# A change to a kernel

A Trainium2 kernel in raw Bass. Each change is traced through the code before it is run; then its result is given, and at the end why.

## The inputs

From the reference program:

~~~python
kernel_name = 'mk_seq_preln_d2_jaxref_r8_4417a1'
~~~

The reference program's inputs, by name, type and shape:

~~~text
L0_attn_x: float32 [2, 1024, 128]
L0_attn_ln1_g: float32 [2, 128]
L0_attn_ln1_b: float32 [2, 128]
L0_attn_ln2_g: float32 [2, 128]
L0_attn_ln2_b: float32 [2, 128]
L0_attn_wq: float32 [2, 128, 128]
L0_attn_bq: float32 [2, 128]
L0_attn_wk: float32 [2, 128, 128]
L0_attn_bk: float32 [2, 128]
L0_attn_wv: float32 [2, 128, 128]
L0_attn_bv: float32 [2, 128]
L0_attn_wo: float32 [2, 128, 128]
L0_attn_w1: float32 [2, 128, 512]
L0_attn_b1: float32 [2, 512]
L0_attn_w2: float32 [2, 512, 128]
L0_ffn_wqkv: float32 [2, 128, 1536]
L0_ffn_q_scale: float32 [2, 64]
L0_ffn_k_scale: float32 [2, 64]
L0_ffn_wo: float32 [2, 512, 128]
L0_ffn_ln_g: float32 [2, 128]
L0_ffn_ln_b: float32 [2, 128]
L0_ffn_w1: float32 [2, 128, 682]
L0_ffn_b1: float32 [2, 682]
L0_ffn_w2: float32 [2, 341, 128]
L0_ffn_b2: float32 [2, 128]
L1_attn_qkv_w: float32 [128, 384]
L1_attn_qkv_b: float32 [384]
L1_attn_rq_w: float32 [128, 32]
L1_attn_rq_b: float32 [32]
L1_attn_rkv_w: float32 [128, 64]
L1_attn_rkv_b: float32 [64]
L1_attn_rout_w: float32 [32, 128]
L1_attn_rout_b: float32 [128]
L1_attn_out_w: float32 [128, 128]
L1_attn_out_b: float32 [128]
L1_attn_gl_w: float32 [8, 1]
L1_attn_gr_w: float32 [8, 1]
L1_ffn_Wr: float32 [128, 64]
L1_ffn_br: float32 [64]
L1_ffn_Wup: float32 [64, 128, 32]
L1_ffn_bup: float32 [64, 32]
L1_ffn_Wgate: float32 [64, 128, 32]
L1_ffn_bgate: float32 [64, 32]
L1_ffn_Wdown: float32 [64, 32, 128]
L1_ffn_bdown: float32 [64, 128]
~~~

## The kernel

This version passes the check below. Parts that the changes do not touch are left out, as marked.

~~~python
from contextlib import ExitStack
import numpy as np
import concourse.bass as bass
from concourse import mybir
P = 128
T = 2048
SEQ = 1024
NB = T // SEQ
NT = T // P
TPS = SEQ // P
CH = 512
NCH = T // CH
# ... lines 13 to 15 left out
FFN_HID = int(P * 4 * 2 / 3)
# ... lines 17 to 19 left out
E = 64
EH = 32
GROUP = 64
NGRP = T // GROUP
BUDGET = NGRP * 16
EBLK = E * EH // P
# ... lines 26 to 33 left out
AX = mybir.AxisListType.X
ds = bass.ds
def build(nc, a, out):
    ctx = ExitStack()
    with ctx, nc.allow_non_contiguous_dma(reason="biases as columns, one element per partition"):
        def sb(name, shape, dt=F32, stack=ctx):
            return stack.enter_context(nc.sbuf_tensor(name, shape, dt))
        groups = {}
        def sems(phase, names, stack=ctx):
            if (phase, stack) not in groups:
                groups[phase, stack] = [stack.enter_context(nc.semaphore(f"{phase}_{n}")) for n in names.split()]
            return groups[phase, stack]
        def clear(group):
            nums = sorted(s.num for s in group)
            first = nums[0]
            for n, after in zip(nums, nums[1:] + [None]):
                if after != n + 1:
                    nc.gpsimd.sem_clear(range(first, n + 1))
                    first = after
        def chain(eng, sem, base=0):
            count = [0]
            def step(ins):
                count[0] += 1
                ins.then_inc(sem, 1)
                eng.wait_ge(sem, base + count[0])
            return step
        psb = ctx.enter_context(nc.psum_tensor("psb", [P, 8, CH], F32))
        X = sb("X", [P, T])
        H = sb("H", [P, T])
        XL = sb("XL", [P, T])
# ... lines 64 to 70 stand in the diff
            return slice(c * CH, (c + 1) * CH)
        loaded, turned, kept, made = sems("start", "loaded turned kept made")
        with ExitStack() as st:
            xtok = sb("xtok", [P, NT, P], stack=st)
            with nc.Block() as block:
                @block.sync
                def _(sp):
                    sp.dma_start(ident[:], a["c_ident"]).then_inc(loaded, 16)
                    sp.dma_start(xtok[:], a["L0_attn_x"].rearrange("b (n p) d -> p (b n) d", p=P)).then_inc(loaded, 16)
# ... lines 80 to 89 stand in the diff
                    for c in range(NCH):
                        dve.wait_ge(turned, c + 1)
                        dve.tensor_copy(X[:, cs(c)], bank[c]).then_inc(kept, 1)
                @block.tensor
                def _(pe):
                    pe.wait_ge(loaded, 32)
                    for c in range(NCH):
                        for j in range(4):
                            last = pe.transpose(psb[:, c, j * P:(j + 1) * P], xtok[:, 4 * c + j, :], ident[:])
                        last.then_inc(turned, 1)
            clear([loaded, turned, kept, made])
        def layer_norm(tag, src, dst, gain=None, bias=None, loads=None, shift=False, add=None):
# ... lines 102 to 105 left out
            with ExitStack() as st:
# ... lines 107 to 111 left out
                total = [0]
# ... lines 113 to 116 left out
                        def _(sp):
                            total[0] = loads(sp, loaded)
                            sp.wait_ge(loaded, total[0])
# ... lines 120 to 181 left out
                def _(pe):
                    for c in range(NCH):
                        for j, w in enumerate(weights):
                            last = pe.matmul(bank[c], w, sources[j][:, cs(c)], start=(j == 0), stop=(j == len(weights) - 1))
                        last.then_inc(summed, 1)
                @block.vector
                def _(dve):
                    for c in range(NCH):
                        dve.wait_ge(summed, c + 1)
                        dve.tensor_tensor(dst[:, cs(c)], dst[:, cs(c)], bank[c], ALU.add).then_inc(added, 1)
            clear(g)
        def full_attention(tag, Q, KH, KL, V, scale, result, bias):
            KB = SEQ // P
            units = [(n, h) for n in range(NT) for h in range(2)]
            NU = len(units)
# ... lines 197 to 199 left out
            with ExitStack() as st:
# ... lines 201 to 210 left out
                with nc.Block() as block:
# ... lines 212 to 262 left out
                    def _(dve):
# ... lines 264 to 280 left out
                        def put(n):
                            dve.wait_ge(mixed, n + 1)
                            dve.tensor_scalar(result[:, n * P:(n + 1) * P], psb[:, 6 + n % 2, 0:P], bias, None, ALU.add).then_inc(put_out, 1)
# ... lines 284 to 296 left out
                    def _(act):
                        def exp(u):
# ... lines 299 to 303 left out
                            act.activation(pr[:, u % NP, :], sview(u), ACT.Exp, bias=nm[:, u % 2:u % 2 + 1], scale=scale,
                                           accum_out=su[:, u % 2:u % 2 + 1]).then_inc(exped, 1)
# ... lines 306 to 317 left out
        def window_attention(tag, Q, K, V, VS, masks, prs, pt, scale):
# ... lines 319 to 324 left out
            with ExitStack() as st:
# ... lines 326 to 334 left out
                with nc.Block() as block:
# ... lines 336 to 343 left out
                    def _(pe):
                        def scores(n):
# ... lines 346 to 354 left out
                            for k in range(HW // 2):
                                for odd in range(2):
                                    for h in range(2):
# ... lines 358 to 360 left out
                                        last = pe.matmul(psb[64 * odd:64 * odd + 64, 2 * (n % 2) + h, k * P:(k + 1) * P], Q[r, j, q:q + 64],
                                                         K[r, j, o:o + P], start=False, stop=True, tile_position=(64 * h, 64 * odd),
                                                         skip_group_check=True)
# ... lines 364 to 415 left out
                        def put(n):
                            j = groups[n][2]
                            t = first_token(n)
                            dve.wait_ge(mixed, n + 1)
                            dve.tensor_copy(Q[:, j, t:t + CH], bank[6 + n % 2]).then_inc(normed, 1)
# ... lines 421 to 560 left out
                    def _(pool):
                        pool.memset(own, 0.0)
                        pool.memset(total, 0.0).then_inc(cleared, 1)
# ... lines 564 to 792 left out
        with ExitStack() as st:
# ... lines 794 to 822 left out
            def issue(sp, sem, parts):
                for d, s in parts:
                    sp.dma_start(d, s).then_inc(sem, 16)
                return 16 * len(parts)
            layer_norm("n3", X, H, add=H, loads=lambda sp, sem: issue(
                sp, sem, [(mask[:].bitcast(U16), a["c_window"].rearrange("p (v n) -> p v n", v=2))] + attention_weights(0)))
            with nc.Fori(0, LAYERS) as l:
# ... lines 830 to 987 left out
                with ExitStack() as sa, nc.Block() as block:
                    gl = sb("F_gl", [P, 2, CH], stack=sa)
                    hb = sb("F_hb", [P, 2, CH], stack=sa)
                    NJ = len(FFN_BLOCKS)
# ... lines 992 to 1037 left out
        HEADS, DH = 16, 8
        LH = 4
        LD = LH * DH
        with ExitStack() as st:
# ... lines 1042 to 1086 left out
                    def _(sp):
                        sp.dma_start(bits[:].bitcast(U16), a["c_bits"]).then_inc(loaded, 16)
                        sp.wait_ge(loaded, 16)
# ... lines 1090 to 1175 left out
                def _(sp):
                    sp.dma_start(lbits[:].bitcast(U16), a["c_lbits"]).then_inc(loaded, 16)
                    sp.dma_start(own[:], a["c_lown"].rearrange("p (o n) -> p o n", o=2)).then_inc(loaded, 16)
                @block.gpsimd
                def _(pool):
                    pool.memset(parts[:], 0.0).then_inc(emptied, 1)
# ... lines 1182 to 1292 left out
            with ExitStack() as sa, nc.Block() as block:
# ... lines 1294 to 1309 left out
                def _(dve):
# ... lines 1311 to 1323 left out
                    for c in range(NCH):
                        dve.wait_ge(out_rdy, c + 1)
                        dve.scalar_tensor_tensor(out=X[:, cs(c)], in0=bank[c], scalar=bout[:, 0:1], in1=X[:, cs(c)],
                                                 op0=ALU.add, op1=ALU.add).then_inc(added, 1)
                @block.scalar
                def _(act):
                    for c in range(NCH):
                        act.wait_ge(gate_rdy, c + 1)
                        act.activation(gt[:, cs(c)], bank[4 + c], ACT.Sigmoid).then_inc(gate, 1)
            clear(g)
        scratch = nc.dram_tensor("group_sums", [T], F32, kind="Internal").ap()
        BIG = 3e38
        PAIRS = EBLK // 2
# ... lines 1337 to 1346 stand in the diff
            def up_weights(b, o):
                return [(wu[:, o, :].rearrange("p (e h) -> p e h", h=EH), a["L1_ffn_Wup"][ds(4 * b, 4)].rearrange("e d h -> d e h")),
                        (wg[:, o, :].rearrange("p (e h) -> p e h", h=EH), a["L1_ffn_Wgate"][ds(4 * b, 4)].rearrange("e d h -> d e h")),
                        (bu[:, o:o + 1], a["L1_ffn_bup"].rearrange("e (h o) -> (e h) o", o=1)[ds(b * P, P), :]),
                        (bg[:, o:o + 1], a["L1_ffn_bgate"].rearrange("e (h o) -> (e h) o", o=1)[ds(b * P, P), :])]
            def down_weights(b, o):
                return [(wd[:, o, :], a["L1_ffn_Wdown"][ds(4 * b, 4)].rearrange("e h d -> (e h) d")),
                        (sel[:, o, :], a["c_select"][:, ds(b * P, P)])]
            def issue(sp, sem, parts):
                for d, s in parts:
                    sp.dma_start(d, s).then_inc(sem, 16)
# ... lines 1358 to 1374 stand in the diff
                while k:
                    half_steps.append((p, k))
# ... lines 1377 to 1383 stand in the diff
            def views(buf, p, k):
                if k == p:
                    v = buf.rearrange("p (b o k) -> p b o k", o=2, k=k)
                    return v[:, :, 0, :], v[:, :, 1, :], None
                v = buf.rearrange("p (b w) -> p b w", w=2 * p)
                m = v[:, :, k:2 * p - k].rearrange("p b (m o k) -> p b m o k", o=2, k=k)
                n = 2 * p // k
# ... lines 1391 to 1621 stand in the diff
                        for o in range(2):
                            sp.wait_ge(down_n, (2 * i + o - 1) * NCH)
# ... lines 1624 to 1631 stand in the diff
                    def pair(i, first):
                        for o in range(2):
                            for c in range(NCH):
                                u = (2 * i + o) * NCH + c
                                if c == 0:
                                    pe.wait_ge(picked, 2 * i + o + 1)
# ... lines 1638 to 1643 stand in the diff
                                    down(u - 1, NCH - 1, 1 - o)
                                if c == 0 and not first:
                                    pe.wait_ge(load[o], i * NL * 16)
                    pair(0, True)
                    with pe.Fori(1, PAIRS) as i:
# ... lines 1649 to 1651 left out
                def _(act):
                    def pair(i, first):
                        for o in range(2):
                            if not first:
                                act.wait_ge(load[o], i * NL * 16)
# ... lines 1657 to 1662 stand in the diff
                def _(dve):
                    def pair(i, first):
                        for o in range(2):
                            for c in range(NCH):
                                u = (2 * i + o) * NCH + c
                                dve.wait_ge(fs_rdy, u + 1)
                                if not (first and o == 0 and c < 2):
# ... lines 1670 to 1681 stand in the diff
            xtok = sb("ytok", [P, NT, P], stack=st)
            @block.tensor
            def _(pe):
                for c in range(NCH):
# ... lines 1686 to 1688 left out
                    last.then_inc(turned, 1)
            @block.vector
            def _(dve):
                for c in range(NCH):
                    dve.wait_ge(turned, c + 1)
                    dve.tensor_copy(xtok[:, 4 * c:4 * c + 4, :], bank[c].rearrange("p (j n) -> p j n", n=P)).then_inc(kept, 1)
# ... lines 1695 to 1701 left out
def constants():
# ... lines 1703 to 1707 left out
    first, second = np.tile(np.cos(rad), (1, 2)), np.tile(np.sin(rad), (1, 2))
# ... lines 1709 to 1744 left out
    l = np.arange(LAT)[None, :]
    parts += [np.where((g < 8) & (l >= 8 * t + g), f(NEG), f(0)) for t in range(TPS) for _ in range(2)]
    parts += [np.where((g < 12) & (g % 4 == 2 * o + np.arange(P)[None, :] // LAT), f(-1), f(0)) for o in range(2)]
    c["c_lbits"] = (np.concatenate(parts, 1).astype(f).view(np.uint32) >> 16).astype(np.uint16)
    c["c_lown"] = np.concatenate([np.arange(32)[None, :] // 8 == 2 * o + row // LAT for o in range(2)], 1).astype(f)
# ... lines 1750 to 1756 stand in the diff
        'L0_ffn_q_scale', 'L0_ffn_k_scale', 'L0_ffn_wo', 'L0_ffn_ln_g', 'L0_ffn_ln_b', 'L0_ffn_w1', 'L0_ffn_b1', 'L0_ffn_w2',
        'L0_ffn_b2', 'L1_attn_qkv_w', 'L1_attn_qkv_b', 'L1_attn_rq_w', 'L1_attn_rq_b', 'L1_attn_rkv_w', 'L1_attn_rkv_b',
        'L1_attn_rout_w', 'L1_attn_rout_b', 'L1_attn_out_w', 'L1_attn_out_b', 'L1_attn_gl_w', 'L1_attn_gr_w', 'L1_ffn_Wr',
# ... lines 1760 to 1777 left out
~~~

## The check

Each version is built for the chip and then run in the instruction-level simulator with its race detector on. The run must end, and the outputs must be finite and agree with the reference within bounds. A version can fail by a data race, a semaphore race, a deadlock, NaN or inf, wrong values, a read of memory that it has not written, or a refusal by the build. The simulator fills memory that was never written with NaN and refuses most reads of bytes that still belong to an earlier tile.

## Change 1, to the kernel above

~~~diff
--- before.py
+++ after.py
@@ -64,7 +64,6 @@
         ident = sb("ident", [P, P])
         identb = sb("identb", [P, P], BF16)
         ones_mean = sb("ones_mean", [P, P])
-        rowsel = sb("rowsel", [P, NCH, P])
         eps = sb("eps", [P, 1])
         bank = [psb[:, i, :] for i in range(8)]
         def cs(c):
@@ -80,10 +79,6 @@
                 @block.vector
                 def _(dve):
                     dve.memset(ones_mean[:], 1.0 / P)
-                    dve.memset(rowsel[:], 0.0).then_inc(made, 1)
-                    dve.wait_ge(made, 1)
-                    for c in range(NCH):
-                        dve.memset(rowsel[32 * c:32 * c + 1, c, :], 1.0)
                     dve.memset(eps[:], EPS).then_inc(made, 1)
                     dve.wait_ge(loaded, 32)
                     dve.tensor_copy(identb[:], ident[:]).then_inc(made, 1)
@@ -1337,10 +1332,11 @@
         with ExitStack() as st:
             wr = sb("M_wr", [P, E], stack=st)
             br = sb("M_br", [P, E], stack=st)
-            qi = sb("M_qi", [E, NGRP], stack=st)
+            qi = sb("M_qi", [P, 2, NT], stack=st)
             tri = sb("M_tri", [P, P], stack=st)
-            wu, wg = (sb(f"M_{n}", [P, 2, P], stack=st) for n in ("wu", "wg"))
-            bu, bg = (sb(f"M_{n}", [P, 2], stack=st) for n in ("bu", "bg"))
+            wu, wg = (sb(f"M_{n}", [P, 3, P], stack=st) for n in ("wu", "wg"))
+            bu, bg = (sb(f"M_{n}", [P, 3], stack=st) for n in ("bu", "bg"))
+            tiny = sb("M_tiny", [P, 1], stack=st)
             bd = sb("M_bd", [E, P], stack=st)
             wd = sb("M_wd", [P, 2, P], stack=st)
             sel = sb("M_sel", [P, 2, P], stack=st)
@@ -1358,17 +1354,16 @@
                 return 16 * len(parts)
             layer_norm("n6", X, XL, loads=lambda sp, sem: issue(
                 sp, sem, [(wr[:], a["L1_ffn_Wr"]), (br[:], a["L1_ffn_br"].rearrange("(o e) -> o e", o=1).broadcast_to([P, E])),
-                          (qi[:], a["c_ranks"]), (tri[:], a["c_before"])] + up_weights(0, 0) + up_weights(1, 1)))
+                          (qi[:], a["c_ranks"].rearrange("p (o n) -> p o n", o=2)), (tri[:], a["c_before"])] + up_weights(0, 0) + up_weights(1, 1)))
             hall = sb("M_hall", [P, EBLK * T], stack=st)
             SAB = sb("M_SAB", [P, 2, SEQ], stack=st)
             FSF = SAB[0:E, :, :].rearrange("p a n -> p (a n)")
             FS2 = sb("M_FS2", [P, T], F32R, stack=st)
-            g = (loaded, load0, load1, up_rdy, gate_rdy, silu, biased, gated, logit, rstep, exped, scored, turned, halved, kept,
-                 compared, summed, turned_g, rowed, written, spread, less, tied, counted, chosen, denom, inverted, spread_d, upper,
-                 weighted) = sems(
-                "M0", "loaded load0 load1 up_rdy gate_rdy silu biased gated logit rstep exped scored turned halved kept "
-                "compared summed turned_g rowed written spread less tied counted chosen denom inverted spread_d upper weighted", st)
-            load = (load0, load1)
+            g = (loaded, load0, load1, load2, up_rdy, gate_rdy, silu, gated, built, logit, soft, shifted, exped, scored, turned, lower, upper, kept,
+                 compared, ended, summed, turned_g, rowed, written, spread, less, tied, counted, rstep, folded, chosen, split, based) = sems(
+                "M0", "loaded load0 load1 load2 up_rdy gate_rdy silu gated built logit soft shifted exped scored turned lower upper kept "
+                "compared ended summed turned_g rowed written spread less tied counted rstep folded chosen split based", st)
+            load = (load0, load1, load2)
             half_steps, p = [], 1
             while p < SEQ:
                 k = p
@@ -1377,7 +1372,8 @@
                     k //= 2
                 p *= 2
             NHS = len(half_steps)
-            full_steps, k = [], SEQ
+            ends_to = np.cumsum([0] + [int(k != p) for p, k in half_steps]).tolist()
+            full_steps, k = [], SEQ // 2
             while k >= GROUP:
                 full_steps.append(k)
                 k //= 2
@@ -1391,231 +1387,255 @@
                 e = buf.rearrange("p (b c k) -> p b c k", c=n, k=k)[:, :, 0:n:n - 1, :]
                 return m[:, :, :, 0, :], m[:, :, :, 1, :], e
             NL = 4
+            NU = EBLK * NCH
+            LATE = NHS
             with ExitStack() as sa, nc.Block() as block:
-                ST = sb("M_ST", [E, T], stack=sa)
-                FAB = sb("M_FAB", [P, 2, T], stack=sa)
-                lg = FAB[:, 1, 0:NT * E].rearrange("p (t e) -> p t e", e=E)
+                ST = sb("M_ST", [P, SEQ], stack=sa)
+                FAB = sb("M_FAB", [P, 3, SEQ], stack=sa)
+                lg = FAB[:, 2, :].rearrange("p (t e) -> p t e", e=E)
                 Gb = H
                 less_b = SAB[:, :, :].rearrange("p a n -> p (a n)").bitcast(BF16).rearrange("p (a n) -> p a n", a=2)
                 tied_b = sb("M_tied", [P, 2, P], BF16, stack=sa)
-                onesb = sb("M_onesb", [P, E], BF16, stack=sa)
-                onesf = sb("M_onesf", [E, E], stack=sa)
+                onesb = sb("M_onesb", [P, 1], BF16, stack=sa)
+                onesf = sb("M_onesf", [P, 1], stack=sa)
+                fold = sb("M_fold", [P, P], stack=sa)
+                carry = sb("M_carry", [P, P], stack=sa)
                 m1 = sb("M_m1", [P, NT], stack=sa)
-                G = sb("M_G", [E, NGRP], stack=sa)
-                Gm = sb("M_Gm", [E, NGRP], stack=sa)
-                GT = sb("M_GT", [NGRP, E], stack=sa)
+                G = sb("M_G", [P, NT], stack=sa)
+                Gm = sb("M_Gm", [P, NT], stack=sa)
+                GT = sb("M_GT", [NT, P], stack=sa)
                 Gc = sb("M_Gc", [P, NT], stack=sa)
-                need = sb("M_need", [E, 6], stack=sa)
-                tt = sb("M_tt", [P, 2, CH], stack=sa)
-                tick = sb("M_tick", [P, 2 * NCH], stack=sa)
+                fewer = sb("M_fewer", [P, NT], stack=sa)
+                picks = sb("M_picks", [P, NT], stack=sa)
+                need = sb("M_need", [P, 8], stack=sa)
+                pair_bank = (6, 2, 4)
                 @block.sync
                 def _(sp):
+                    issue(sp, load[2], up_weights(2, 2))
                     issue(sp, loaded, [(bd[:], a["L1_ffn_bdown"])] + down_weights(0, 0) + down_weights(1, 1))
-                    def fetch(i):
-                        for o in range(2):
-                            sp.wait_ge(biased, (2 * i + o - 1) * NCH)
-                            issue(sp, load[o], up_weights(2 * i + o, o))
-                    with sp.Fori(1, PAIRS - 1) as i:
-                        fetch(i)
+                    for b in range(3, EBLK):
+                        sp.wait_ge(gated, (b - 2) * NCH)
+                        issue(sp, load[b % 3], up_weights(b, b % 3))
                     sp.wait_ge(rowed, 1)
-                    sp.dma_start(scratch.rearrange("(q e) -> q e", e=E), GT[:]).then_inc(written, 16)
+                    sp.dma_start(scratch.rearrange("(h q e) -> q h e", h=2, e=E), GT[:, :].rearrange("q (h e) -> q h e", e=E)).then_inc(written, 16)
                     sp.wait_ge(written, 16)
                     sp.dma_start(Gb[:], scratch.rearrange("(o n) -> o n", o=1).broadcast_to([P, T])).then_inc(spread, 16)
-                    fetch(PAIRS - 1)
                     sp.wait_ge(loaded, 16 * 5)
                 @block.tensor
                 def _(pe):
-                    def unit(i, o, c, first, early=False):
-                        u = (2 * i + o) * NCH + c
-                        if c == 0 and not early:
-                            pe.wait_ge(load[o], i * NL * 16)
-                        if not first:
-                            pe.wait_ge(silu, u)
-                        pe.matmul(bank[6], wu[:, o, :], XL[:, cs(c)], start=True, stop=True).then_inc(up_rdy, 1)
-                        if not first:
-                            pe.wait_ge(biased, u)
-                        pe.matmul(bank[7], wg[:, o, :], XL[:, cs(c)], start=True, stop=True).then_inc(gate_rdy, 1)
-                    def block4(i, o):
-                        for c in range(NCH):
-                            unit(i, o, c, False)
-                    for t in range(NT):
-                        last = pe.matmul(psb[:, t // 8, (t % 8) * E:(t % 8 + 1) * E], XL[:, t * P:(t + 1) * P], wr[:], start=True, stop=True)
-                    last.then_inc(logit, 1)
-                    for c in range(2):
-                        unit(0, 0, c, c == 0, True)
-                    pe.wait_ge(scored, 1)
-                    for t in range(NT):
-                        last = pe.transpose(psb[0:E, 2 + t // 4, (t % 4) * P:(t % 4 + 1) * P], lg[:, t, :], ident[:])
-                    last.then_inc(turned, 1)
-                    for u in range(2, 2 * NCH):
-                        unit(0, u // NCH, u % NCH, False, True)
-                    with pe.Fori(1, PAIRS - 2) as i:
-                        for o in range(2):
-                            block4(i, o)
+                    def unit(u):
+                        b, c = divmod(u, NCH)
+                        k = pair_bank[u % 3]
+                        if c == 0 and b >= 2:
+                            pe.wait_ge(load[b % 3], (b // 3 + (b % 3 == 2)) * NL * 16)
+                        if u >= 3:
+                            pe.wait_ge(silu, u - 2)
+                        elif u:
+                            pe.wait_ge(kept, u)
+                        pe.matmul(bank[k], wu[:, b % 3, :], XL[:, cs(c)], start=True, stop=True).then_inc(up_rdy, 1)
+                        if u >= 3:
+                            pe.wait_ge(gated, u - 2)
+                        pe.matmul(bank[k + 1], wg[:, b % 3, :], XL[:, cs(c)], start=True, stop=True).then_inc(gate_rdy, 1)
+                    for h in range(2):
+                        for t in range(TPS):
+                            last = pe.matmul(psb[:, h, t * E:(t + 1) * E], XL[:, (h * TPS + t) * P:(h * TPS + t + 1) * P], wr[:], start=True, stop=True)
+                        last.then_inc(logit, 1)
+                    unit(0)
+                    for h in range(2):
+                        pe.wait_ge(scored, h + 1)
+                        for t in range(TPS):
+                            last = pe.transpose(psb[0:E, 2 + 2 * h + t // 4, (t % 4) * P:(t % 4 + 1) * P], lg[:, h * TPS + t, :], ident[:])
+                        last.then_inc(turned, 1)
+                    for u in range(1, LATE + 3):
+                        unit(u)
                     pe.wait_ge(summed, 1)
-                    pe.transpose(psb[0:NGRP, 4, 0:E], G[:], ident[0:E, 0:E]).then_inc(turned_g, 1)
+                    pe.transpose(psb[0:NT, 0, 0:P], G[:], ident[:]).then_inc(turned_g, 1)
+                    for u in range(LATE + 3, NU):
+                        unit(u)
                     for m in range(NT):
-                        if m % 2 == 0:
-                            unit(PAIRS - 2, m // 2 // NCH, m // 2 % NCH, False)
-                        pe.wait_ge(less, 2 * m + 2)
-                        for c in range(NCH):
-                            last = pe.matmul(psb[0:E, c, :], onesb[:], less_b[:, m % 2, cs(c)], start=(m == 0), stop=False, skip_group_check=True)
+                        pe.wait_ge(less, min(2 * m + 2, 2 * NT - 1))
+                        for n in range(m, NT):
+                            pe.matmul(psb[:, 1, n:n + 1], less_b[:, m % 2, n * P:(n + 1) * P], onesb[:], start=(m == 0 and n == 0), stop=False,
+                                      skip_group_check=True)
                         pe.wait_ge(tied, m + 1)
-                        last = pe.matmul(psb[0:E, m // 4, (m % 4) * P:(m % 4 + 1) * P], onesb[:], tied_b[:, m % 2, :],
-                                         start=False, stop=(m == NT - 1), skip_group_check=True)
-                        last.then_inc(counted, 1)
-                    for o in range(2):
-                        block4(PAIRS - 1, o)
-                    pe.wait_ge(chosen, 1)
-                    for c in range(NCH):
-                        last = pe.matmul(psb[32 * c:32 * c + 32, 4, :], onesf[:, 0:32], FSF[:, cs(c)],
-                                         start=True, stop=True)
-                    last.then_inc(denom, 1)
-                    pe.wait_ge(inverted, 1)
-                    for c in range(NCH):
-                        pe.matmul(psb[0:E, c, :], rowsel[:, c, 0:E], FAB[:, 0, 0:CH], start=True, stop=True).then_inc(spread_d, 1)
+                        pe.matmul(psb[:, 1, m:m + 1], tied_b[:, m % 2, :], onesb[:], start=False, stop=(m == NT - 1),
+                                  skip_group_check=True).then_inc(counted, 1)
+                    pe.wait_ge(built, 6)
+                    pe.wait_ge(rstep, 3)
+                    pe.matmul(psb[:, 0, 0:1], fold[:], need[:, 0:1], start=True, stop=True).then_inc(folded, 1)
+                    pe.wait_ge(rstep, 7)
+                    pe.matmul(psb[:, 0, 2:3], fold[:], need[:, 3:4], start=True, stop=True).then_inc(folded, 1)
+                    pe.wait_ge(rstep, 10)
+                    pe.matmul(psb[:, 0, 4:5], fold[:], need[:, 5:6], start=True, stop=False)
+                    pe.matmul(psb[:, 0, 4:5], carry[:], need[:, 6:7], start=False, stop=True).then_inc(folded, 1)
+                    pe.wait_ge(loaded, 16 * 5)
+                    for c in range(NCH):
+                        pe.wait_ge(chosen, c // 2 + 1)
+                        pe.matmul(bank[4 + c], bd[:], FSF[:, cs(c)], start=True, stop=True, skip_group_check=True).then_inc(based, 1)
                 @block.scalar
                 def _(act):
-                    def unit(i, o, c, first):
-                        u = (2 * i + o) * NCH + c
+                    def unit(u):
+                        b, c = divmod(u, NCH)
                         act.wait_ge(up_rdy, u + 1)
-                        act.activation(hall[:, ds((2 * i + o) * T + c * CH, CH)], bank[6], ACT.Silu, bias=bu[:, o:o + 1]).then_inc(silu, 1)
-                        act.wait_ge(gate_rdy, u + 1)
-                        if not first:
-                            act.wait_ge(gated, u - 1)
-                        act.activation(tt[:, c % 2, :], bank[7], ACT.Identity, bias=bg[:, o:o + 1]).then_inc(biased, 1)
-                    def pair(i, first):
-                        for o in range(2):
-                            for c in range(NCH):
-                                unit(i, o, c, first and o == 0 and c < 2)
-                    act.wait_ge(rstep, 4)
-                    act.activation(lg, lg, ACT.Exp).then_inc(exped, 1)
-                    pair(0, True)
-                    act.wait_ge(halved, 2)
-                    act.activation(ST[:, :], psb[0:E, 2:6, :].rearrange("p a n -> p (a n)"), ACT.Copy).then_inc(kept, 1)
-                    with act.Fori(1, PAIRS) as i:
-                        pair(i, False)
-                    for c in range(NCH):
-                        act.wait_ge(weighted, c + 1)
-                        act.activation(FS2[0:E, cs(c)], FSF[:, cs(c)], ACT.Copy).then_inc(upper, 1)
+                        act.activation(hall[:, b * T + c * CH:b * T + (c + 1) * CH], bank[pair_bank[u % 3]], ACT.Silu, bias=bu[:, b % 3:b % 3 + 1]).then_inc(silu, 1)
+                    for h in range(2):
+                        act.wait_ge(shifted, h + 1)
+                        act.activation(lg[:, h * TPS:(h + 1) * TPS, :], lg[:, h * TPS:(h + 1) * TPS, :], ACT.Exp).then_inc(exped, 1)
+                    halves = [psb[0:E, 2 + 2 * h:4 + 2 * h, :].rearrange("p a n -> p (a n)") for h in range(2)]
+                    act.wait_ge(turned, 1)
+                    act.activation(SAB[0:E, 0, :], halves[0], ACT.Copy).then_inc(lower, 1)
+                    act.activation(ST[0:E, :], halves[0], ACT.Copy).then_inc(kept, 1)
+                    unit(0)
+                    act.wait_ge(upper, 1)
+                    act.activation(ST[E:P, :], halves[1], ACT.Copy).then_inc(kept, 1)
+                    unit(1)
+                    for i, (p, k) in enumerate(half_steps):
+                        _, _, e = views(SAB[:, i % 2, :], p, k)
+                        _, _, d = views(SAB[:, 1 - i % 2, :], p, k)
+                        if e is not None:
+                            act.wait_ge(compared, 2 * i)
+                            if ends_to[i]:
+                                act.wait_ge(ended, ends_to[i])
+                            act.activation(d, e, ACT.Copy).then_inc(ended, 1)
+                        unit(i + 2)
+                    for u in range(NHS + 2, NU):
+                        unit(u)
+                    for c in range(NCH):
+                        act.wait_ge(chosen, c // 2 + 1)
+                        act.activation(FS2[0:E, cs(c)], FSF[:, cs(c)], ACT.Copy).then_inc(split, 1)
                 @block.gpsimd
                 def _(pool):
-                    def pair(i):
-                        for o in range(2):
-                            for c in range(NCH):
-                                u = (2 * i + o) * NCH + c
-                                u8 = o * NCH + c
-                                h = hall[:, ds((2 * i + o) * T + c * CH, CH)]
-                                pool.wait_ge(biased, u + 1)
-                                pool.wait_ge(silu, u + 1)
-                                pool.tensor_tensor(tick[:, u8:u8 + 1], eps[:], eps[:], ALU.mult)
-                                pool.tensor_tensor(h, h, tt[:, c % 2, :], ALU.mult).then_inc(gated, 1)
-                    with pool.Fori(0, PAIRS) as i:
-                        pair(i)
+                    pool.memset(onesf[:], 1.0)
+                    pool.memset(onesb[:], 1.0)
+                    pool.memset(tiny[:], 1e-6)
+                    pool.memset(fewer[:], 0.0)
+                    step = chain(pool, built)
+                    step(pool.memset(carry[:], 0.0))
+                    for r in range(2):
+                        rows = slice(r * E, (r + 1) * E)
+                        for h in range(2):
+                            step(pool.tensor_copy(fold[rows, h * E:(h + 1) * E], ident[rows, rows]))
+                    pool.tensor_copy(carry[0:E, E:P], ident[0:E, 0:E]).then_inc(built, 1)
                 @block.vector
                 def _(dve):
-                    step = chain(dve, rstep)
-                    dve.memset(onesb[:], 1.0)
-                    step(dve.memset(onesf[:], 1.0))
-                    dve.wait_ge(logit, 1)
-                    step(dve.tensor_tensor(lg, psb[:, 0:2, :].rearrange("p a (t e) -> p (a t) e", e=E),
-                                           br[:, :].unsqueeze(1).broadcast_to([P, NT, E]), ALU.add))
-                    step(dve.tensor_reduce(m1[:], lg, AX, ALU.max))
-                    step(dve.tensor_tensor(lg, lg, m1[:].unsqueeze(2).broadcast_to([P, NT, E]), ALU.subtract))
-                    dve.wait_ge(exped, 1)
-                    step(dve.tensor_reduce(m1[:], lg, AX, ALU.add))
-                    step(dve.reciprocal(m1[:], m1[:]))
-                    dve.tensor_tensor(lg, lg, m1[:].unsqueeze(2).broadcast_to([P, NT, E]), ALU.mult).then_inc(scored, 1)
-                    dve.wait_ge(turned, 1)
-                    halves = [psb[0:E, 2 + 2 * i:4 + 2 * i, :].rearrange("p a n -> p (a n)") for i in range(2)]
-                    dve.tensor_copy(SAB[0:E, 0, :], halves[0]).then_inc(halved, 1)
-                    dve.tensor_scalar(SAB[E:P, 0, :], halves[1], -1.0, None, ALU.mult).then_inc(halved, 1)
-                    dve.wait_ge(halved, 2)
-                    count = 0
-                    def put(ins):
-                        nonlocal count
-                        count += 1
-                        ins.then_inc(compared, 1)
+                    def unit(u):
+                        b, c = divmod(u, NCH)
+                        h = hall[:, b * T + c * CH:b * T + (c + 1) * CH]
+                        dve.wait_ge(silu, u + 1)
+                        dve.wait_ge(gate_rdy, u + 1)
+                        dve.scalar_tensor_tensor(out=h, in0=bank[pair_bank[u % 3] + 1], scalar=bg[:, b % 3:b % 3 + 1], in1=h,
+                                                 op0=ALU.add, op1=ALU.mult).then_inc(gated, 1)
+                    halves = [lg[:, h * TPS:(h + 1) * TPS, :] for h in range(2)]
+                    tops = [m1[:, h * TPS:(h + 1) * TPS] for h in range(2)]
+                    spreads = [t.unsqueeze(2).broadcast_to([P, TPS, E]) for t in tops]
+                    step = chain(dve, soft)
+                    for h in range(2):
+                        dve.wait_ge(logit, h + 1)
+                        step(dve.tensor_tensor(halves[h], psb[:, h, :].rearrange("p (t e) -> p t e", e=E),
+                                               br[:, :].unsqueeze(1).broadcast_to([P, TPS, E]), ALU.add))
+                        step(dve.tensor_reduce(tops[h], halves[h], AX, ALU.max))
+                        dve.tensor_tensor(halves[h], halves[h], spreads[h], ALU.subtract).then_inc(shifted, 1)
+                    for h in range(2):
+                        dve.wait_ge(exped, h + 1)
+                        step(dve.tensor_reduce(tops[h], halves[h], AX, ALU.add))
+                        step(dve.reciprocal(tops[h], tops[h]))
+                        dve.tensor_tensor(halves[h], halves[h], spreads[h], ALU.mult).then_inc(scored, 1)
+                    dve.wait_ge(turned, 2)
+                    dve.tensor_scalar(SAB[E:P, 0, :], psb[0:E, 4:6, :].rearrange("p a n -> p (a n)"), -1.0, None, ALU.mult).then_inc(upper, 1)
+                    dve.wait_ge(lower, 1)
+                    dve.wait_ge(upper, 1)
                     for i, (p, k) in enumerate(half_steps):
-                        src, dst = SAB[:, i % 2, :], SAB[:, 1 - i % 2, :]
-                        lo, hi, e = views(src, p, k)
-                        dlo, dhi, d = views(dst, p, k)
+                        lo, hi, _ = views(SAB[:, i % 2, :], p, k)
+                        dlo, dhi, _ = views(SAB[:, 1 - i % 2, :], p, k)
                         if i:
-                            dve.wait_ge(compared, count)
-                        put(dve.tensor_tensor(dlo, lo, hi, ALU.max))
-                        put(dve.tensor_tensor(dhi, lo, hi, ALU.min))
-                        if e is not None:
-                            put(dve.tensor_copy(d, e))
-                    dve.wait_ge(compared, count)
-                    put(dve.tensor_copy(FAB[0:E, 0, 0:SEQ], SAB[0:E, NHS % 2, :]))
-                    put(dve.tensor_scalar(FAB[0:E, 0, SEQ:T], SAB[E:P, NHS % 2, :], -1.0, None, ALU.mult))
+                            dve.wait_ge(compared, 2 * i)
+                        if ends_to[i]:
+                            dve.wait_ge(ended, ends_to[i])
+                        dve.tensor_tensor(dlo, lo, hi, ALU.max).then_inc(compared, 1)
+                        dve.tensor_tensor(dhi, lo, hi, ALU.min).then_inc(compared, 1)
+                        unit(i)
+                    step = chain(dve, compared, 2 * NHS)
+                    dve.wait_ge(compared, 2 * NHS)
+                    dve.wait_ge(ended, ends_to[NHS])
+                    step(dve.tensor_scalar(FAB[0:E, 0, :], SAB[E:P, NHS % 2, :], -1.0, None, ALU.mult))
+                    dve.tensor_tensor(FAB[0:E, 1, :], SAB[0:E, NHS % 2, :], FAB[0:E, 0, :], ALU.max)
+                    step(dve.tensor_tensor(FAB[E:P, 1, :], SAB[0:E, NHS % 2, :], FAB[0:E, 0, :], ALU.min))
                     for i, k in enumerate(full_steps):
-                        lo, hi, _ = views(FAB[0:E, i % 2, :], k, k)
-                        dlo, dhi, _ = views(FAB[0:E, 1 - i % 2, :], k, k)
-                        dve.wait_ge(compared, count)
-                        put(dve.tensor_tensor(dlo, lo, hi, ALU.max))
-                        put(dve.tensor_tensor(dhi, lo, hi, ALU.min))
-                    ranked = FAB[0:E, len(full_steps) % 2, :].rearrange("p (q n) -> p q n", n=GROUP)
-                    dve.wait_ge(compared, count)
+                        lo, hi, _ = views(FAB[:, 1 - i % 2, :], k, k)
+                        dlo, dhi, _ = views(FAB[:, i % 2, :], k, k)
+                        dve.tensor_tensor(dlo, lo, hi, ALU.max)
+                        step(dve.tensor_tensor(dhi, lo, hi, ALU.min))
+                    ranked = FAB[:, 1 - len(full_steps) % 2, :].rearrange("p (q n) -> p q n", n=GROUP)
                     dve.tensor_reduce(G[:], ranked, AX, ALU.add).then_inc(summed, 1)
+                    dve.tensor_reduce(Gm[:], ranked, AX, ALU.min)
                     dve.wait_ge(turned_g, 1)
-                    dve.tensor_copy(GT[:], psb[0:NGRP, 4, 0:E]).then_inc(rowed, 1)
+                    dve.tensor_copy(GT[:], psb[0:NT, 0, 0:P]).then_inc(rowed, 1)
                     dve.wait_ge(summed, 1)
-                    g2 = G[:, :].rearrange("p (m o) -> p m o", o=2)
-                    step(dve.tensor_copy(Gc[0:E, :], g2[:, :, 0]))
-                    step(dve.tensor_copy(Gc[E:P, :], g2[:, :, 1]))
-                    step(dve.tensor_reduce(Gm[:], ranked, AX, ALU.min))
+                    for h in range(2):
+                        for o in range(2):
+                            last = dve.tensor_copy(Gc[o * E:(o + 1) * E, h * TPS:(h + 1) * TPS],
+                                                   G[h * E:(h + 1) * E, :].rearrange("p (m o) -> p m o", o=2)[:, :, o])
+                    last.then_inc(summed, 1)
+                    for u in range(LATE, NU):
+                        unit(u)
+                    dve.wait_ge(summed, 2)
+                    dve.wait_ge(built, 6)
                     dve.wait_ge(spread, 16)
                     for m in range(NT):
                         if m >= 2:
                             dve.wait_ge(counted, m - 1)
                         s = Gc[:, m:m + 1]
                         w = (m + 1) * P
-                        dve.tensor_scalar(less_b[:, m % 2, 0:w], Gb[:, 0:w], s, None, ALU.is_lt).then_inc(less, 1)
                         if w < T:
-                            dve.tensor_scalar(less_b[:, m % 2, w:T], Gb[:, w:T], s, None, ALU.is_le).then_inc(less, 1)
-                        else:
-                            dve.memset(need[:, 5:6], 0.0).then_inc(less, 1)
+                            dve.tensor_scalar(less_b[:, m % 2, w:T], Gb[:, w:T], s, None, ALU.is_le, ALU.add, accum_out=fewer[:, m:m + 1]).then_inc(less, 1)
+                        dve.tensor_scalar(less_b[:, m % 2, m * P:w], Gb[:, m * P:w], s, None, ALU.is_lt).then_inc(less, 1)
                         dve.scalar_tensor_tensor(out=tied_b[:, m % 2, :], in0=Gb[:, m * P:w], scalar=s, in1=tri[:],
                                                  op0=ALU.is_equal, op1=ALU.mult).then_inc(tied, 1)
+                    dve.wait_ge(less, 2 * NT - 1)
                     dve.wait_ge(counted, NT)
-                    w1, w2, w3 = FSF, FAB[0:E, 0, :], FAB[0:E, 1, :]
-                    step(dve.scalar_tensor_tensor(out=w2.rearrange("p (q e) -> p q e", e=E),
-                                                  in0=psb[0:E, 0:4, :].rearrange("p a (q e) -> p (a q) e", e=E), scalar=float(BUDGET),
-                                                  in1=ident[0:E, 0:E].unsqueeze(1).broadcast_to([E, NGRP, E]), op0=ALU.is_lt, op1=ALU.mult))
-                    step(dve.tensor_reduce(need[:, 2:3], w2, AX, ALU.add))
-                    step(dve.tensor_scalar(need[:, 4:5], need[:, 2:3], 0.0, BIG, ALU.is_equal, ALU.mult))
-                    step(dve.tensor_scalar(qi[:], qi[:], need[:, 2:3], None, ALU.is_equal))
-                    step(dve.tensor_tensor(qi[:], qi[:], Gm[:], ALU.mult))
-                    step(dve.tensor_reduce(need[:, 0:1], qi[:], AX, ALU.add))
-                    step(dve.tensor_tensor(need[:, 0:1], need[:, 0:1], need[:, 4:5], ALU.add))
-                    dve.wait_ge(kept, 1)
-                    step(dve.tensor_scalar(w1, ST[:, :], need[:, 0:1], None, ALU.is_gt, ALU.add, accum_out=need[:, 1:2]))
-                    step(dve.scalar_tensor_tensor(out=need[:, 3:4], in0=need[:, 2:3], scalar=float(GROUP), in1=need[:, 1:2],
+                    step = chain(dve, rstep)
+                    w1, w2, w3 = (FAB[:, i, :] for i in range(3))
+                    step(dve.tensor_tensor(picks[:], psb[:, 1, 0:NT], fewer[:], ALU.subtract))
+                    step(dve.tensor_tensor(picks[:], picks[:], qi[:, 1, :], ALU.is_lt))
+                    step(dve.tensor_reduce(need[:, 0:1], picks[:], AX, ALU.add))
+                    dve.wait_ge(folded, 1)
+                    step(dve.tensor_copy(need[:, 1:2], psb[:, 0, 0:1]))
+                    step(dve.scalar_tensor_tensor(out=picks[:], in0=qi[:, 0, :], scalar=need[:, 1:2], in1=Gm[:], op0=ALU.is_equal, op1=ALU.mult))
+                    step(dve.tensor_scalar(need[:, 2:3], need[:, 1:2], 0.0, BIG, ALU.is_equal, ALU.mult))
+                    step(dve.tensor_reduce(need[:, 3:4], picks[:], AX, ALU.add))
+                    dve.wait_ge(folded, 2)
+                    step(dve.tensor_tensor(need[:, 4:5], need[:, 2:3], psb[:, 0, 2:3], ALU.add))
+                    dve.wait_ge(kept, 2)
+                    step(dve.tensor_scalar(w2, ST[:, :], need[:, 4:5], None, ALU.is_equal, ALU.add, accum_out=need[:, 6:7]))
+                    step(dve.tensor_scalar(w1, ST[:, :], need[:, 4:5], None, ALU.is_gt, ALU.add, accum_out=need[:, 5:6]))
+                    step(dve.tensor_tensor_scan(w3, onesf[:, 0:1].broadcast_to([P, SEQ]), w2, 0.0, ALU.mult, ALU.add))
+                    dve.wait_ge(folded, 3)
+                    step(dve.scalar_tensor_tensor(out=need[:, 0:1], in0=need[:, 1:2], scalar=float(GROUP), in1=psb[:, 0, 4:5],
                                                   op0=ALU.mult, op1=ALU.subtract))
-                    step(dve.tensor_scalar(w2, ST[:, :], need[:, 0:1], None, ALU.is_equal))
-                    step(dve.tensor_tensor_scan(w3, onesf[:, 0:1].broadcast_to([E, T]), w2, 0.0, ALU.mult, ALU.add))
-                    step(dve.scalar_tensor_tensor(out=w3, in0=w3, scalar=need[:, 3:4], in1=w2, op0=ALU.is_le, op1=ALU.mult))
+                    step(dve.scalar_tensor_tensor(out=w3, in0=w3, scalar=need[:, 0:1], in1=w2, op0=ALU.is_le, op1=ALU.mult))
                     step(dve.tensor_tensor(w1, w1, w3, ALU.add))
-                    dve.tensor_tensor(w1, w1, ST[:, :], ALU.mult).then_inc(chosen, 1)
-                    dve.wait_ge(denom, 1)
-                    step(dve.tensor_scalar(FAB[:, 0, 0:CH], bank[4], 1e-6, None, ALU.add))
-                    dve.reciprocal(FAB[:, 0, 0:CH], FAB[:, 0, 0:CH]).then_inc(inverted, 1)
-                    for c in range(NCH):
-                        dve.wait_ge(spread_d, c + 1)
-                        if c == 0:
-                            dve.wait_ge(chosen, 1)
-                        dve.tensor_tensor(FSF[:, cs(c)], w1[:, cs(c)], psb[0:E, c, :], ALU.mult).then_inc(weighted, 1)
-                    for c in range(NCH):
-                        dve.wait_ge(upper, c + 1)
+                    for h in range(2):
+                        r = slice(h * E, (h + 1) * E)
+                        dve.tensor_tensor(FSF[:, h * SEQ:(h + 1) * SEQ], w1[r, :], ST[r, :], ALU.mult).then_inc(chosen, 1)
+                    for c in range(NCH):
+                        dve.wait_ge(split, c + 1)
+                        if c % 2 == 0:
+                            dve.wait_ge(chosen, c // 2 + 1)
                         dve.tensor_tensor(FS2[E:P, cs(c)], FSF[:, cs(c)], FS2[0:E, cs(c)], ALU.subtract)
             clear(g)
             NL = 2
-            g = (load0, load1, picked, fs_rdy, hid, down_n, added) = sems("M3", "load0 load1 picked fs_rdy hid down_n added", st)
+            g = (load0, load1, picked, fs_rdy, hid, down_n, totalled, guarded, inverted, normed, added, built) = sems(
+                "M3", "load0 load1 picked fs_rdy hid down_n totalled guarded inverted normed added built", st)
+            PART = T // EBLK // 2
             load = (load0, load1)
             with ExitStack() as sa, nc.Block() as block:
                 selr = sb("M_selr", [P, 2, P], F32R, stack=sa)
                 hb = sb("M_hb", [P, 2, CH], stack=sa)
+                every = sb("M_every", [E, P], stack=sa)
+                den = XL
+                @block.gpsimd
+                def _(pool):
+                    pool.memset(every[:], 1.0).then_inc(built, 1)
                 @block.sync
                 def _(sp):
                     with sp.Fori(1, PAIRS) as i:
@@ -1624,8 +1644,12 @@
                             issue(sp, load[o], down_weights(2 * i + o, o))
                 @block.tensor
                 def _(pe):
-                    for c in range(NCH):
-                        pe.matmul(bank[4 + c], bd[:], FSF[:, cs(c)], start=True, stop=True, skip_group_check=True)
+                    def total(c):
+                        if c == 0:
+                            pe.wait_ge(built, 1)
+                        if c >= 2:
+                            pe.wait_ge(guarded, c - 1)
+                        pe.matmul(bank[2 + c % 2], every[:], FSF[:, cs(c)], start=True, stop=True).then_inc(totalled, 1)
                     def down(u, c, o):
                         pe.wait_ge(hid, u + 1)
                         pe.matmul(bank[4 + c], wd[:, o, :], hb[:, c % 2, :], start=False, stop=True, skip_group_check=True).then_inc(down_n, 1)
@@ -1638,6 +1662,8 @@
                                 if not (first and o == 0 and c < 2):
                                     pe.wait_ge(hid, u - 1)
                                 pe.matmul(bank[c % 2], selr[:, o, :], FS2[:, cs(c)], start=True, stop=True).then_inc(fs_rdy, 1)
+                                if first and 1 <= u <= NCH:
+                                    total(u - 1)
                                 if c:
                                     down(u - 1, c - 1, o)
                                 elif not (first and o == 0):
@@ -1657,6 +1683,9 @@
                                 act.wait_ge(fs_rdy, (2 * i + o - 1) * NCH)
                             act.activation(selr[:, o, :], sel[:, o, :], ACT.Copy).then_inc(picked, 1)
                     pair(0, True)
+                    for c in range(NCH):
+                        act.wait_ge(totalled, c + 1)
+                        act.activation(den[:, cs(c)], bank[2 + c % 2], ACT.Identity, bias=tiny[:, 0:1]).then_inc(guarded, 1)
                     with act.Fori(1, PAIRS) as i:
                         pair(i, False)
                 @block.vector
@@ -1670,12 +1699,24 @@
                                     dve.wait_ge(down_n, u - 1)
                                 dve.tensor_tensor(hb[:, c % 2, :], hall[:, ds((2 * i + o) * T + c * CH, CH)], bank[c % 2],
                                                   ALU.mult).then_inc(hid, 1)
+                                if c % 2:
+                                    if first:
+                                        dve.wait_ge(guarded, 1)
+                                    part = den[:, ds((2 * i + o) * 2 * PART + c // 2 * PART, PART)]
+                                    dve.reciprocal(part, part).then_inc(inverted, 1)
                     pair(0, True)
+                    dve.wait_ge(guarded, NCH)
                     with dve.Fori(1, PAIRS) as i:
                         pair(i, False)
-                    dve.wait_ge(down_n, EBLK * NCH)
-                    for c in range(NCH):
-                        dve.tensor_tensor(X[:, cs(c)], X[:, cs(c)], bank[4 + c], ALU.add).then_inc(added, 1)
+                    dve.wait_ge(inverted, 2 * EBLK)
+                    for c in range(NCH):
+                        dve.wait_ge(down_n, EBLK * NCH - NCH + c + 1)
+                        dve.tensor_tensor(H[:, cs(c)], bank[4 + c], den[:, cs(c)], ALU.mult).then_inc(normed, 1)
+                        if c:
+                            dve.wait_ge(normed, c)
+                            dve.tensor_tensor(X[:, cs(c - 1)], X[:, cs(c - 1)], H[:, cs(c - 1)], ALU.add).then_inc(added, 1)
+                    dve.wait_ge(normed, NCH)
+                    dve.tensor_tensor(X[:, cs(NCH - 1)], X[:, cs(NCH - 1)], H[:, cs(NCH - 1)], ALU.add).then_inc(added, 1)
             clear(g)
         g = turned, kept, stored = sems("end", "turned kept stored")
         with ExitStack() as st, nc.Block() as block:
@@ -1750,7 +1791,8 @@
     c["c_same"] = (np.arange(P)[:, None] // 8 == np.arange(P)[None, :] // 8).astype(f)
     c["c_select"] = np.tile((np.arange(E)[:, None] == np.arange(E * EH)[None, :] // EH).astype(f), (2, 1))
     c["c_before"] = (np.arange(P)[:, None] < np.arange(P)[None, :]).astype(f)
-    c["c_ranks"] = np.tile(np.arange(1, NGRP + 1).astype(f), (E, 1))
+    i, m = np.arange(P)[:, None], np.arange(NT)[None, :]
+    c["c_ranks"] = np.concatenate([NT * (i // E) + m + 1, BUDGET - P * (NT - 1 - m) + 0 * i], 1).astype(f)
     return {k: np.ascontiguousarray(v) for k, v in c.items()}
 _INS = ['L0_attn_x', 'L0_attn_ln1_g', 'L0_attn_ln1_b', 'L0_attn_ln2_g', 'L0_attn_ln2_b', 'L0_attn_wq', 'L0_attn_bq', 'L0_attn_wk',
         'L0_attn_bk', 'L0_attn_wv', 'L0_attn_bv', 'L0_attn_wo', 'L0_attn_w1', 'L0_attn_b1', 'L0_attn_w2', 'L0_ffn_wqkv',
~~~

### Trace

Step 1. Hunks in order.
- `rowsel` and its memsets are removed; `made` loses a wait.
- Weights: `wu`, `wg`, `bu`, `bg` get three slots; `qi` becomes [P,2,NT]; `tiny` is new.
- Semaphore group M0 is renamed and has `load2`; `ends_to` is new; `full_steps` starts at 512.
- M0 block: ST, G and Gm are re-laid over 128 partitions, FAB becomes [P, 3, SEQ] and GT [NT, P]. Units rotate over bank pairs (6,7), (2,3), (4,5). Sort ends move to ACT, gating moves to DVE, and ranks go into bank 1 columns.
- M3 block: `every`, `den = XL`, totals in banks 2 and 3, reciprocals in slices, and a final multiply into H.
- `c_ranks` becomes [128, 32].

Step 2. Names. The M0 tuple and string both run `loaded load0 load1 load2 ... split based`, 33 in the same order; M3 has 12 in both. The only printed reader of `rowsel` is deleted; left-out lines are not shown. No remaining wait needs the dropped `made` increment. Space shrinks: FAB 16 to 12 KiB, ST 8 to 4 KiB, `tt` and `rowsel` gone, against about 2 KiB of additions.

Step 3. Weight loads. EBLK = 16, NCH = 4, NU = 64. Is `(b // 3 + (b % 3 == 2)) * NL * 16` right? Slot 2 takes b = 2, 5, 8, 11, 14: b = 2 gives 64, b = 14 gives 5*64 = 320. Slot 0 takes 3..15 by the block and b = 0 by the norm: b = 15 gives 320, five issues. b = 13 gives 256, four issues. Refill b waits `gated, (b - 2) * NCH`; b = 3 waits 4, block 0 fully consumed by PE, ACT and DVE. The previous use of the slot has therefore landed, and one semaphore never has two sets in flight.

Step 4. Early PSUM. Logits go to banks 0 and 1, with `logit` per half, so DVE reads bank 0 while PE writes bank 1. Unit 0 uses 6 and 7. Transposes write banks 2-3, then 4-5. ACT reads 2-3 (`lower`, then `kept` 1). DVE reads 4-5 (`upper`), and ACT reads 4-5 only after `act.wait_ge(upper, 1)`, so no two-engine collision occurs there. Unit 1 (banks 2, 3) waits `kept` 1, unit 2 (banks 4, 5) waits `kept` 2. Unit 3 (banks 6, 7) waits `silu` 1 and `gated` 1. This holds up to u = 63 with 61 and 61.

Step 5. Softmax. Could the second-loop reduce overwrite `tops[h]` while the subtract reads it? `dve.wait_ge(exped, h + 1)` comes after ACT's `shifted` wait, so the subtract has finished. The other reads follow a `step`.

Step 6. Sort with ACT doing the ends. NHS = 1+2+...+10 = 55. At step i DVE waits `compared` 2i and `ended` `ends_to[i]`, the copies of steps below i; ACT waits the same two before its copy. ACT reads src and writes ends of dst, while DVE writes the middle. Dst was src of step i-1: DVE's reads are covered by `compared` 2i, ACT's by `ended`. Steps with k == p have no ends and cover the whole buffer. Afterwards DVE waits 110 and `ends_to[55]`.

Step 7. Can the three engines lock? At DVE step i the copy of step i-1 sits after ACT unit(i). That needs PE's up of unit i, whose latest prior need is `gated` i-3, satisfied at DVE step i-4. ACT unit(i+2) needs PE past unit i+1's gate, `gated` i-1, met by DVE unit(i-2). The chain runs forward. At the end PE issues units up to 57; u = 57 needs `gated` 55, exactly units 0..54 from the half steps. Then PE waits `summed`, which DVE gives next. SP's last refill waits `gated` 52, below 55, so it reaches `rowed`. Units 58..63 then meet DVE units 55..63.

Step 8. Merge. Negated `SAB[E:P]` is ascending, so max and min against the descending half make two bitonic rows. Four steps 512, 256, 128, 64 go FAB 1→0→1→0→1, and `ranked` is `FAB[:, 1]`. The unwaited max is followed by a waited min on the same strict FIFO engine. `lg` in FAB slot 2 is dead after the transposes.

Step 9. Group order. G[h*64+e, q] means group 16h+q. GT lands in DRAM at h*1024+q*64+e, which is group*64+e. `Gc` column h*8+m on partition o*64+e takes q = 2m+o, the same flat index. `summed` 2 covers the copies, and by order Gm too.

Step 10. Ranking. Bank 1, m = 0: n = 0 has start=True and clears the bits of the whole bank; columns 1..15 have start=False and find clear bits, so they overwrite. Later m adds. The Trainium skill's PSUM page gives this first_mm-only-once idiom for disjoint columns. `less` gives 2 for m = 0..14 and 1 for m = 15, total 31, matching `min(2 * m + 2, 2 * NT - 1)`. Slot reuse at m waits `counted` m-1, the matmuls of m-2. A later group score counts as greater when not `is_le`: rank = psum + 128*(15-m) - fewer; `c_ranks` column two is 512 - 128*(15-m). Column 15 of `fewer` is zeroed by Pool, and DVE waits `built` 6 (one memset, four copies, one copy). `onesb` is ordered for PE through DVE's `less`.

A point that stays open: `accum_out` fp32 with a bf16 output is a form not otherwise printed; the accumulator itself is fp32 and the terms are 0 or 1.

Step 11. Threshold chain. `rstep` reaches 3 at `need[:, 0:1]`, 7 at `need[:, 3:4]`, 10 at `need[:, 5:6]`: the PE waits agree. `fold` sums rows e and 64+e for both halves. `carry` adds first-half ties only to the second half. So need0 = 64*groups - greater - earlier ties, and the scan compares `is_le` within each half. DVE reads bank 0 only after each `folded`, and PE's next write there waits a later `rstep`. need0 is rewritten after PE read it at `folded` 1. `w2` overwrites `ranked`, already reduced.

Step 12. Weights. FSF overlays less_b; `counted` 16 ends PE's reads. Both inputs `w1[r]`, `ST[r]` start in one quadrant. ACT and DVE wait `chosen` per half, and DVE waits `split` per chunk. The bias matmul opens banks 4..7 with start=True after every unit was gated, with `loaded` 80 for five DMAs.

Step 13. M3. Totals use banks 2 and 3 so the accumulators' bits survive. PE issues total(0) at u = 1, total(2) at u = 3 after `guarded` 1. ACT's first pair has no wait, so it reaches the totals. DVE at u = 1 waits `guarded` 1 after its `hid`, which PE and ACT deliver without DVE. Slices of 64: first pair covers 0..255, inside chunk 0; the rest follow `guarded` 4. 32 reciprocals equal `2 * EBLK`. XL has no other reader here; `tiny` was written in the earlier block.

Step 14. Tail. The down for chunk c of the last block is number 61+c, matching `EBLK * NCH - NCH + c + 1`. Reading bank 4+c meets PE only on later banks. The `normed` c wait precedes adding chunk c-1. Dividing after the sum covers the bias term too, as both are linear in the weights.

Step 15. No fault was found. The riskiest new access is ACT's end copy inside the ping-pong buffer, closed by `dve.wait_ge(ended, ends_to[i])` with `act.wait_ge(compared, 2 * i)`. What remains is the bf16-output accumulate and lines not printed. The forecast is a pass.

Verdict before the run: it passes the check (chance of passing: 83 in 100).

### Result

The version passed the check. It also gave the right result on a Trainium2 chip.

## Why change 1 passed

A near version failed with a data race:

~~~text
RaceCondition: Serialization hazard (Pool instruction with Q7 core 4 writing SBUF partitions 64-79 then Pool instruction with Q7 core 0 writing SBUF partitions 64-79): the earlier instruction is Pool instruction #290 and engine Pool is only synchronized with Pool instructions through #285 when the current instruction issues; two Q7 cores both reading, or both writing, the same 16 SBUF partitions at the same time can corrupt data and hang the Pool engine (seen on trn2 hardware). Make the Pool engine wait for the earlier instruction's completion before it issues the current one.
Earlier instruction:
[cut]
~~~

From that version to this one:

~~~diff
--- before.py
+++ after.py
@@ -1461,5 +1461,5 @@
                         pe.matmul(psb[:, 1, m:m + 1], tied_b[:, m % 2, :], onesb[:], start=False, stop=(m == NT - 1),
                                   skip_group_check=True).then_inc(counted, 1)
-                    pe.wait_ge(built, 1)
+                    pe.wait_ge(built, 6)
                     pe.wait_ge(rstep, 3)
                     pe.matmul(psb[:, 0, 0:1], fold[:], need[:, 0:1], start=True, stop=True).then_inc(folded, 1)
@@ -1510,11 +1510,10 @@
                     pool.memset(tiny[:], 1e-6)
                     pool.memset(fewer[:], 0.0)
-                    pool.memset(carry[:], 0.0)
                     step = chain(pool, built)
+                    step(pool.memset(carry[:], 0.0))
                     for r in range(2):
                         rows = slice(r * E, (r + 1) * E)
                         for h in range(2):
-                            pool.tensor_copy(fold[rows, h * E:(h + 1) * E], ident[rows, rows])
-                    step(pool.tensor_copy(need[:, 7:8], eps[:]))
+                            step(pool.tensor_copy(fold[rows, h * E:(h + 1) * E], ident[rows, rows]))
                     pool.tensor_copy(carry[0:E, E:P], ident[0:E, 0:E]).then_inc(built, 1)
                 @block.vector
@@ -1581,5 +1580,5 @@
                         unit(u)
                     dve.wait_ge(summed, 2)
-                    dve.wait_ge(built, 2)
+                    dve.wait_ge(built, 6)
                     dve.wait_ge(spread, 16)
                     for m in range(NT):
~~~

The easiest place to break is the Pool setup block. `carry` is a [P, P] tile, so `pool.memset(carry[:], 0.0)` starts at partition 0 and core 4 writes partitions 64-79. The r = 1 copies into `fold[rows, h * E:(h + 1) * E]` start at partition 64, and cores are counted from the operand's start, so core 0 writes 64-79.

The rule comes from the message: two cores writing the same 16 partitions must be separated by a wait for completion, although the bytes belong to different tiles. The GPSIMD page gives the ground: consecutive Pool instructions are no barrier between cores.

In the near version the memset and all four copies carried no wait. Pool was synchronized only through #285 while #290 was outstanding. #290 is likely the `carry` memset, and the later instruction likely the first r = 1 copy; the message names neither.

Here `step(pool.memset(carry[:], 0.0))` makes Pool wait for the memset. Each core runs its instructions in order, so the four earlier memsets have finished too. Each `fold` copy is also a `step`, though the last copy, into `carry[0:E, E:P]`, does not need those waits against this hazard: it starts at 0 and puts cores 0 to 3 on partitions 0-63, which the r = 1 copies do not touch. `built` then counts 1 + 4 + 1 = 6, matching both `wait_ge(built, 6)`.

The trace in hindsight. The pass rests on steps 3 to 14, whose recounted totals hold: 55 half steps, 31 `less`, `rstep` 3, 7 and 10, 32 reciprocals. But the trace missed the place the near version broke. Step 10 only counts `built` 6 "(one memset, four copies, one copy)" and never asks whether Pool's own instructions need waits among themselves; step 15 names ACT's end copy as riskiest. The result settles step 10's open doubt about `accum_out` with a bf16 output, in the simulator and, by the stated chip result, on trn2. Step 2 on `rowsel` readers rested partly on left-out lines; the pass settles that as well.

To carry over. When a change adds Pool compute instructions whose operands start at different partitions, map each one's cores from its start partition and check for a completion wait wherever two cores touch the same 16 partitions, even in different tiles.
